# A change to a kernel

A Trainium2 kernel in raw Bass. Each change is traced through the code before it is run; then its result is given, and at the end why.

## The inputs

From the reference program:

~~~python
kernel_name = 'mk_gnn_preln_d1_gnn_r8_6d69e6'
~~~

The reference program's inputs, by name, type and shape:

~~~text
x: float32 [6250, 64]
src: int32 [200000]
dst: int32 [200000]
edge_attr_8: float32 [200000, 8]
L0_gnn_pp_W1: float32 [64, 64]
L0_gnn_pp_b1: float32 [64]
L0_gnn_pp_W2: float32 [64, 64]
L0_gnn_pp_b2: float32 [64]
L0_gnn_pi_W1: float32 [128, 64]
L0_gnn_pi_b1: float32 [64]
L0_gnn_pi_W2: float32 [64, 64]
L0_gnn_pi_b2: float32 [64]
L0_gnn_pi_W3: float32 [64, 512]
L0_gnn_ii_W1: float32 [64, 64]
L0_gnn_ii_b1: float32 [64]
L0_gnn_ii_W2: float32 [64, 64]
L0_gnn_ii_b2: float32 [64]
~~~

## The kernel

This version passes the check below. Parts that the changes do not touch are left out, as marked.

~~~python
from contextlib import ExitStack
import numpy as np
import concourse.bass as bass
from concourse import mybir
def program(nc, x, src, dst, edge_attr, pp_W1, pp_b1, pp_W2, pp_b2, pi_W1, pi_b1, pi_W2, pi_b2, pi_W3,
            ii_W1, ii_b1, ii_W2, ii_b2, out, u_tab, v_tab, loc_tab):
    f32, i32, u32, bf16 = mybir.dt.float32, mybir.dt.int32, mybir.dt.uint32, mybir.dt.bfloat16
    ALU, ACT, AX = mybir.AluOpType, mybir.ActivationFunctionType, mybir.AxisListType
    N, D = x.shape
    E, NB = edge_attr.shape
    P = 128
    EPS = 1e-5
    NPP = 50
    NP = N // NPP
    PAIRS = NPP // 2
    CHUNKS = [(q, min(4, PAIRS - q)) for q in range(0, PAIRS, 4)]
    HALVES = [(q, min(2, PAIRS - q)) for q in range(0, PAIRS, 2)]
    HPC = 2
    TILES = 4
    GE = P * TILES
    UN = 4
    NG = -(-E // (GE * UN)) * UN
    ITERS = NG // UN
    FULL = E // GE
    PART = (E - FULL * GE) // TILES
    RB = 4
    RQ = NG // RB
    W = 64
    BW = 512
    NBLK = -(-N // BW)
    F = NB * D
    FC = F // P
    NBT = TILES * NB
    QT = P // TILES
    PASSES = [1, 4, ITERS // 2]
    AHEAD = 2
    CUTS = [0, UN * PASSES[1] + AHEAD, UN * PASSES[2] + AHEAD, FULL]
    assert NP * NPP == N and RQ * RB == NG and RQ <= P and PART * TILES + FULL * GE == E and F == FC * P
    assert 3 * NB <= QT and 2 * D == P and 2 * W == P
    ctx = ExitStack()
    with ctx:
        def sb(name, shape, dt=f32):
            return ctx.enter_context(nc.sbuf_tensor(name, shape, dt))
        def sem(name):
            return ctx.enter_context(nc.semaphore(name))
        def sems(name, n):
            return [sem(f"{name}{i}") for i in range(n)]
        x_sb = sb("x_sb", [NP, NPP * D])
        basis = sb("basis", [P, (NG + 2) * NBT])
        src_e = sb("src_e", [P, (NG + UN) * TILES], i32)
        dst_e = sb("dst_e", [P, NG * TILES])
        loc_e = sb("loc_e", [P, NG * TILES])
        base_row = sb("base_row", [1, NG], i32)
# ... lines 54 to 56 left out
        iota_f = sb("iota_f", [P, BW])
        iota_i = sb("iota_i", [P, 2], i32)
        iota_p = sb("iota_p", [P, 1])
        iota_8 = sb("iota_8", [P, 1])
        spread = sb("spread", [P, NB, D], bf16)
        g_sb = sb("g_sb", [P, FC, D])
        w_out = sb("w_out", [D + 1, D])
        z_bias = sb("z_bias", [P, 1])
        s_bias = sb("s_bias", [P, 1])
# ... lines 66 to 68 left out
        u_rows = sb("u_rows", [P, UN, TILES, D])
# ... lines 70 to 80 left out
        tt_sb = sb("tt_sb", [P, 2, 2 * P])
# ... lines 82 to 91 left out
        wt = sb("wt", [D, 3, D])
        a12 = sb("a12", [D, 2, D])
        w3t = sb("w3t", [D, F])
# ... lines 95 to 97 left out
        uvw = sb("uvw", [P, 2, P])
        stats = sb("stats", [NP, 6, NPP])
        h_t = sb("h_t", [P, 2, 4 * NP])
        a_t = sb("a_t", [P, 2, 4 * NP])
        u_out = sb("u_out", [NP, 2, 4, D])
        v_parts = sb("v_parts", [NP, 2, 4, 3, D], bf16)
        v_rest = sb("v_rest", [NP, 2, 4, D])
        rowst = sb("rowst", [RQ, 4, RB])
        span1 = sb("span1", [1, 1])
        base_f = sb("base_f", [1, NG])
        ones1 = sb("ones1", [1, P])
        loc_rows = sb("loc_rows", [RQ, RB, TILES, P], bf16)
        src_rows = sb("src_rows", [RQ, RB, GE])
        dst_rows = sb("dst_rows", [RQ, RB, GE])
        src_raw = src_rows[:, :, :].bitcast(i32)
        dst_raw = dst_rows[:, :, :].bitcast(i32)
        dst_cut = st_sb[0:RQ, :, :]
        node_area = o_sb[0:NP, :, :, :].rearrange("p a c e -> p (a c e)")
        xn = node_area[:, 0:NPP * D].rearrange("p (i d) -> p i d", d=D)
        bn = node_area[:, NPP * D:NPP * (D + 6)].rearrange("p (i s) -> p i s", s=6)
        hot_blk = o_sb[:, 1, :, :]
        spread_ps = ctx.enter_context(nc.psum_tensor("spread_ps", [P, TILES, FC * P], f32))
        bank = [spread_ps[:, i, :] for i in range(TILES)] + [
            ctx.enter_context(nc.psum_tensor(f"bank{i}", [P, 512], f32))[:, :] for i in range(TILES, 8)]
# ... lines 122 to 126 left out
        weights_in = sem("weights_in")
        padded = sem("padded")
        zeroed = sem("zeroed")
        consts = sem("consts")
        rows_in = sem("rows_in")
        rows_f = sem("rows_f")
        basis_in = sems("basis_in", 3)
        ln = sem("ln")
        sq_done = sem("sq_done")
        normed_v = sem("normed_v")
        prep = sem("prep")
        wprep_pe = sem("wprep_pe")
        wprep_dve = sem("wprep_dve")
        ht_ps_ready = sem("ht_ps_ready")
        ht_ready = sem("ht_ready")
        a_ps_ready = sem("a_ps_ready")
        a_ready = sem("a_ready")
        uv_ps_ready = sem("uv_ps_ready")
        v_first = sem("v_first")
        v_rested = sem("v_rested")
        uv_ready = sem("uv_ready")
        v_split = sem("v_split")
        tables_out = sems("tables_out", 2)
        loc_out = sem("loc_out")
        cols_ps = sem("cols_ps")
        cols_read = sem("cols_read")
        flag_ready = sem("flag_ready")
        held = sem("held")
        idx_ready = sems("idx_ready", UN)
        u_in = sems("u_in", UN)
# ... lines 157 to 173 left out
        tt_ready = sems("tt_ready", UN)
        t_ps_ready = sems("t_ps_ready", UN)
# ... lines 176 to 197 left out
        def slot(u, lag):
            return (u - lag) % UN
        def count(it, u, lag):
            return it + 2 + (u - lag) // UN
        def dma_count(it, u, lag):
            return it + 1 + (u - lag) // UN
        def has(u, lag, first, last):
            return (not first or u >= lag) and (not last or u < lag)
        N_TAB = [16 * len(HALVES[i::2]) * 2 for i in range(2)]
        N_WEIGHT_DMAS = 17
        @block.sync
        def _(sp):
# ... lines 210 to 219 left out
                             idx[FULL * GE:E].rearrange("(q e) -> q e", q=1)).then_inc(rows_in, 16)
            bv = basis[:, :].rearrange("p (g f) -> p g f", f=NBT)
            def load_basis(k):
                lo, hi = CUTS[k:k + 2]
                sp.dma_start(bv[:, lo:hi, :], edge_attr[lo * GE:hi * GE, :].rearrange(
                    "(g p j) b -> p g (j b)", p=P, j=TILES)).then_inc(basis_in[k], 16)
            load_basis(0)
            sp.wait_ge(prep, 9)
            sp.dma_start(loc_tab.rearrange("(b q) e -> q b e", b=RB),
                         loc_rows[:, :, :, :].rearrange("q b j p -> q b (j p)")).then_inc(loc_out, 16)
            u_v = u_tab.rearrange("(p i) d -> p i d", i=NPP)
            v_v = v_tab.rearrange("(p i) w d -> p i (w d)", i=NPP)
            for h, (q0, n) in enumerate(HALVES):
                sp.wait_ge(uv_ready, h + 1)
                sp.dma_start(u_v[:, 2 * q0:2 * (q0 + n), :], u_out[:, h % 2, 0:2 * n, :]).then_inc(
                    tables_out[h % 2], 16)
                sp.wait_ge(v_split, h + 1)
                sp.dma_start(v_v[:, 2 * q0:2 * (q0 + n), :],
                             v_parts[:, h % 2, 0:2 * n, :, :].rearrange("p i w d -> p i (w d)")
                             ).then_inc(tables_out[h % 2], 16)
            sp.wait_ge(tables_out[0], N_TAB[0])
            sp.wait_ge(tables_out[1], N_TAB[1])
            sp.wait_ge(loc_out, 16)
            sp.wait_ge(cols_read, 2 * TILES + 3)
            sp.wait_ge(flag_ready, 1)
            is_fast = sp.value_load(fast[0:1, 0:1], min_val=0, max_val=1)
            def body(it, first, last):
                for u in range(UN):
                    if has(u, 0, first, last):
                        start = sp.value_load(base_row[0:1, bass.ds(it * UN + u, 1)], min_val=0, max_val=N - W)
                        if not first:
                            sp.wait_ge(hot_t_ready[u], count(it, u, UN))
                        sp.dma_start(loc_bc[:, u, :], loc_tab[bass.ds(it * UN + u, 1), :].to_broadcast(
                            [P, GE])).then_inc(loc_in[u], 16)
                        if not first:
                            sp.wait_ge(vt_ready[u], count(it, u, UN))
                        sp.dma_start(v_win[0:W, u, :, :], v_tab[bass.ds(start, W), 0:2, :]).then_inc(v_in[u], 16)
                        sp.dma_start(v_win[W:P, u, 0, :], v_tab[bass.ds(start, W), 2, :]).then_inc(v_in[u], 16)
            with sp.If(is_fast):
                body(0, True, False)
                load_basis(1)
                load_basis(2)
                sp.dma_start(bv[0:PART, FULL, :], edge_attr[FULL * GE:E, :].rearrange(
                    "(p j) b -> p (j b)", j=TILES)).then_inc(basis_in[2], 16)
                with sp.Fori(1, ITERS) as it:
                    body(it, False, False)
            with sp.Else():
                load_basis(1)
                load_basis(2)
                sp.dma_start(bv[0:PART, FULL, :], edge_attr[FULL * GE:E, :].rearrange(
                    "(p j) b -> p (j b)", j=TILES)).then_inc(basis_in[2], 16)
            ov = out.rearrange("(p i) d -> p (i d)", i=NPP)
            half = 24 * D
            sp.wait_ge(y_ready, 3)
# ... lines 274 to 278 left out
        def _(pool):
# ... lines 280 to 289 left out
            nc.gpsimd.memset(uvw[:], 0.0)
            nc.gpsimd.iota(iota_i[:, 0:1], pattern=[[0, 1]], base=0, channel_multiplier=1)
            pool.drain().then_inc(consts, 1)
            nc.gpsimd.iota(iota_f[:], pattern=[[1, BW]], base=0, channel_multiplier=0,
                           allow_small_or_imprecise_dtypes=True)
            nc.gpsimd.memset(v_win[:], 0.0)
            nc.gpsimd.memset(b_parts[:], 0.0)
            nc.gpsimd.memset(t_sb[:], 1.0)
            nc.gpsimd.memset(src_e[:, NG * TILES:], 0)
            nc.gpsimd.memset(acc[:], 0.0)
            pool.drain().then_inc(consts, 1)
            pool.wait_ge(tables_out[0], N_TAB[0])
            pool.wait_ge(tables_out[1], N_TAB[1])
            pool.wait_ge(flag_ready, 1)
            is_fast = pool.value_load(fast[0:1, 0:1], min_val=0, max_val=1)
            def body(it, first, last):
                for u in range(UN):
                    if has(u, 0, first, last):
                        pool.wait_ge(idx_ready[u], dma_count(it, u, 0))
                        if not first:
                            pool.wait_ge(ut_ps_ready[u], count(it, u, UN))
                        pool.sem_inc(held, 1)
                        for j in range(TILES):
                            pool.indirect_dma_start(
                                out=u_rows[:, u, j, :], out_offset=None, in_=u_tab[:, :],
                                in_offset=bass.IndirectOffsetOnAxis(ap=idx_u[:, u, j:j + 1].bitcast(u32), axis=0),
                            ).then_inc(u_in[u], 16)
# ... lines 317 to 335 left out
        def _(act):
# ... lines 337 to 346 left out
            act.wait_ge(padded, 1)
            act.dma_start(w1[0:D, 0:D], pp_W1).then_inc(weights_in, 16)
            act.dma_start(w1[D:P, D:P], pp_W1).then_inc(weights_in, 16)
            act.wait_ge(rows_in, 96)
            nc.scalar.copy(dst_rows[:, :, :], dst_raw).then_inc(rows_f, 1)
            act.wait_ge(ln, 5)
            nc.scalar.activation(stats[:, 4, :], stats[:, 3, :], ACT.Sqrt).then_inc(sq_done, 1)
            nc.scalar.copy(src_rows[:, :, :], src_raw).then_inc(rows_f, 1)
            def u_v_rows(h):
                n = HALVES[h][1]
                uv = bank[3 + h % 2][0:NP, 0:n * 4 * D].rearrange("p (i w d) -> p i w d", w=2, d=D)
                act.wait_ge(uv_ps_ready, h + 1)
                if h >= 2:
                    act.wait_ge(tables_out[h % 2], 32 * (h // 2))
                nc.scalar.copy(v_parts[:, h % 2, 0:2 * n, 0, :], uv[:, :, 1, :]).then_inc(v_first, 1)
                nc.scalar.copy(u_out[:, h % 2, 0:2 * n, :], uv[:, :, 0, :]).then_inc(uv_ready, 1)
            def v_second(h):
                n = HALVES[h][1]
                act.wait_ge(v_rested, h + 1)
                nc.scalar.copy(v_parts[:, h % 2, 0:2 * n, 2, :], v_rest[:, h % 2, 0:2 * n, :]).then_inc(v_first, 1)
            for c in range(len(CHUNKS) + 2):
                if c < len(CHUNKS):
                    n = CHUNKS[c][1] * NP
# ... lines 370 to 384 left out
                        u_v_rows(h)
                        if h >= 1:
                            v_second(h - 1)
            v_second(len(HALVES) - 1)
            act.wait_ge(consts, 3)
            act.wait_ge(flag_ready, 1)
            act.wait_ge(wprep_dve, 6)
            is_fast = act.value_load(fast[0:1, 0:1], min_val=0, max_val=1)
            def tanh_z(r):
                return nc.scalar.activation(tt_sb[:, r, :], z_ps, ACT.Tanh, bias=z_bias[:, 0:1])
# ... lines 395 to 405 left out
            def body(it, first, last):
                for u in range(UN):
                    if has(u, 0, first, last):
                        act.wait_ge(bt_ps_ready[u], count(it, u, 0))
                        if has(u, 2, first, False):
                            act.wait_ge(spread_ready[slot(u, 2)], count(it, u, 2))
                        nc.scalar.copy(bt_sb[:, u % 2, :], bt_ps).then_inc(bt_ready[u], 1)
                        nc.scalar.copy(idx_u[:, u, :], src_e[:, bass.ds(((it + 1) * UN + u) * TILES, TILES)]
                                       ).then_inc(idx_ready[u], 1)
                        if has(u, 2, first, False):
                            act.wait_ge(s2_ready[slot(u, 2)], count(it, u, 2))
                        copy_st(ut_sb[:, u % 2, :]).then_inc(ut_ready[u], 1)
                    if has(u, 2, first, last):
                        k = slot(u, 2)
                        act.wait_ge(z_ready[k], count(it, u, 2))
                        if has(u, 4, first, False):
                            act.wait_ge(t_ps_ready[slot(u, 4)], count(it, u, 4))
                        tanh_z(k % 2).then_inc(tt_ready[k], 1)
                        act.wait_ge(t_ps_ready[k], count(it, u, 2))
                        if has(u, 4, first, False):
                            act.wait_ge(seg_ready[slot(u, 4)], count(it, u, 4))
                        copy_t(k % 2).then_inc(t_ready[k], 1)
# ... lines 428 to 446 left out
        def _(dve):
# ... lines 448 to 475 left out
                    last = nc.vector.tensor_scalar(xn[:, i, :], x3[:, i, :], stats[:, 0, i:i + 1],
                                                   stats[:, 5, i:i + 1], ALU.subtract, ALU.mult)
                last.then_inc(normed_v, 1)
            dve.wait_ge(wprep_pe, 1)
            nc.vector.tensor_copy(wt[:].rearrange("p a d -> p (a d)"), bank[6][0:D, 0:3 * D])
            nc.vector.tensor_copy(w3t[:], bank[7][0:D, :]).then_inc(wprep_dve, 1)
            dve.wait_ge(wprep_pe, 2)
            nc.vector.tensor_copy(a12[:].rearrange("p a d -> p (a d)"), bank[6][0:D, 0:2 * D]).then_inc(wprep_dve, 1)
            dve.wait_ge(wprep_pe, 3)
            nc.vector.tensor_copy(uvw[0:D, 0, :], bank[6][0:D, 128:128 + P])
            nc.vector.tensor_copy(uvw[D:P, 1, :], bank[6][D:P, 128:128 + P]).then_inc(wprep_dve, 1)
            nc.vector.tensor_copy(s_bias[:], bank[6][:, 0:1]).then_inc(wprep_dve, 1)
            nc.vector.tensor_copy(g_sb[:].rearrange("p c d -> p (c d)"), bank[7][:, 0:FC * D]).then_inc(wprep_dve, 1)
            dve.wait_ge(ln, 7)
            dve.wait_ge(consts, 3)
            nc.vector.tensor_scalar(spread[:], iota_f[:, 0:NB].unsqueeze(2).to_broadcast([P, NB, D]), iota_8[:, 0:1], None, ALU.is_equal).then_inc(wprep_dve, 1)
            def split_v(halves):
                for h in halves:
                    n = HALVES[h][1]
                    uv = bank[3 + h % 2][0:NP, 0:n * 4 * D].rearrange("p (i w d) -> p i w d", w=2, d=D)
                    r, parts = v_rest[:, h % 2, 0:2 * n, :], v_parts[:, h % 2, 0:2 * n]
                    dve.wait_ge(v_first, 2 * h + 1)
                    dve.wait_ge(uv_ready, h + 1)
                    nc.vector.tensor_tensor(r, uv[:, :, 1, :], parts[:, :, 0, :], ALU.subtract).then_inc(v_rested, 1)
            def finish_v(halves):
                for h in halves:
                    n = HALVES[h][1]
                    r, parts = v_rest[:, h % 2, 0:2 * n, :], v_parts[:, h % 2, 0:2 * n]
                    dve.wait_ge(v_first, min(2 * h + 3, 2 * len(HALVES)))
                    nc.vector.tensor_tensor(parts[:, :, 1, :], r, parts[:, :, 2, :], ALU.subtract).then_inc(v_split, 1)
            dve.wait_ge(rows_f, 1)
            nc.vector.tensor_reduce(out=rowst[:, 0, :], in_=dst_rows[:], axis=AX.X, op=ALU.min).then_inc(prep, 1)
            nc.vector.scalar_tensor_tensor(out=dst_cut, in0=dst_rows[:], scalar=float(N), in1=dst_rows[:],
                                           op0=ALU.is_lt, op1=ALU.mult).then_inc(prep, 1)
            dve.wait_ge(prep, 2)
            nc.vector.tensor_reduce(out=rowst[:, 1, :], in_=dst_cut, axis=AX.X, op=ALU.max).then_inc(prep, 1)
            nc.vector.tensor_scalar(rowst[:, 2, :], rowst[:, 0, :], float(N - W), None, ALU.min).then_inc(prep, 1)
            dve.wait_ge(prep, 4)
            nc.vector.tensor_tensor(rowst[:, 3, :], rowst[:, 1, :], rowst[:, 2, :], ALU.subtract).then_inc(prep, 1)
            for b in range(RB):
                nc.vector.tensor_scalar(loc_rows[:, b, :, :], dst_rows[:, b, :].rearrange("q (p j) -> q j p", j=TILES),
                                        rowst[:, 2, b:b + 1], None, ALU.subtract).then_inc(prep, 1)
            sv = src_e[:, 0:NG * TILES].rearrange("p (g j) -> p g j", j=TILES)
            dv = dst_e[:, :].rearrange("p (g j) -> p g j", j=TILES)
            for h in range(len(HALVES)):
                split_v([h])
                if h >= 1:
                    finish_v([h - 1])
            finish_v([len(HALVES) - 1])
            for k in range(2 * TILES):
                dve.wait_ge(cols_ps, k + 1)
                dest = (sv if k < TILES else dv)[:, :, k % TILES]
                nc.vector.tensor_copy(dest, bank[6 + k % 2][:, 0:NG]).then_inc(cols_read, 1)
            dve.wait_ge(cols_ps, 2 * TILES + 1)
            nc.vector.tensor_reduce(out=span1[:, 0:1], in_=bank[6][0:1, 0:NG], axis=AX.X,
                                    op=ALU.max).then_inc(cols_read, 1)
            nc.vector.tensor_copy(base_f[:], bank[7][0:1, 0:NG]).then_inc(cols_read, 1)
            dve.wait_ge(cols_read, 2 * TILES + 1)
            nc.vector.tensor_scalar(fast[:], span1[:, 0:1], float(W), None, ALU.is_lt).then_inc(flag_ready, 1)
            nc.vector.tensor_copy(base_row[:], bank[7][0:1, 0:NG]).then_inc(cols_read, 1)
            dve.wait_ge(consts, 3)
            dve.wait_ge(flag_ready, 1)
            is_fast = dve.value_load(fast[0:1, 0:1], min_val=0, max_val=1)
            def window_destinations():
                dve.wait_ge(cols_ps, 2 * TILES + 2)
                nc.vector.tensor_tensor(loc_e[:, :].rearrange("p (g j) -> p g j", j=TILES), dv,
                                        bank[6][:, 0:NG].unsqueeze(2).to_broadcast([P, NG, TILES]),
                                        ALU.subtract).then_inc(cols_read, 1)
                dve.wait_ge(cols_read, 2 * TILES + 4)
            def products(r):
                return nc.vector.tensor_tensor(
                    o_sb[:, r, :, :].rearrange("p c (j e) -> p j c e", j=TILES),
# ... lines 548 to 554 left out
            def split_first(n, s, used):
                parts, _ = split_views(s)
                if used is not None:
                    dve.wait_ge(bt_ps_ready[s + 1], used)
                nc.vector.tensor_copy(parts[:, :, :, 0:NB], split_values(n)).then_inc(part1[s], 1)
            def split_rest(n, s, made):
                parts, left = split_views(s)
                dve.wait_ge(part1[s], made)
                nc.vector.tensor_tensor(left, split_values(n), parts[:, :, :, 0:NB], ALU.subtract
                                        ).then_inc(rest[s], 1)
            def split_second(s, made):
                parts, left = split_views(s)
                dve.wait_ge(rest[s], made)
                nc.vector.tensor_copy(parts[:, :, :, NB:2 * NB], left).then_inc(part2[s], 1)
            def split_third(s, made):
                parts, left = split_views(s)
                dve.wait_ge(part2[s], made)
                nc.vector.tensor_tensor(parts[:, :, :, 2 * NB:3 * NB], left, parts[:, :, :, NB:2 * NB],
                                        ALU.subtract).then_inc(part3[s], 1)
# ... lines 574 to 624 left out
            with dve.If(is_fast):
# ... lines 626 to 629 left out
                    nc.vector.tensor_copy(idx_u[:, k, :], src_e[:, k * TILES:(k + 1) * TILES]
                                          ).then_inc(idx_ready[k], 1)
                window_destinations()
                dve.wait_ge(basis_in[0], 16)
                split_first(0, 0, None)
                split_rest(0, 0, 2)
                split_second(0, 2)
                split_third(0, 2)
                body(0, True, False)
                for k in range(3):
                    if k:
                        dve.wait_ge(basis_in[k], 16 * k)
                    with dve.Fori(PASSES[k], (PASSES + [ITERS])[k + 1]) as it:
                        body(it, False, False)
                body(ITERS, False, True)
                for k in range(UN):
                    dve.wait_ge(acc_done[k], ITERS + 1)
            with dve.Else():
                window_destinations()
                for k in range(3):
                    dve.wait_ge(basis_in[k], 16 * max(k, 1))
                dve.sem_inc(g_seg, 1)
                with dve.Fori(0, NG) as g:
                    nc.vector.tensor_copy(idx_u[:, 0, :], src_e[:, bass.ds(g * TILES, TILES)])
# ... lines 654 to 696 left out
        def _(pe):
            TWICE = (slice(0, D), slice(D, P))
# ... lines 699 to 703 left out
                last = nc.tensor.transpose(bank[7][0:D, b * D:(b + 1) * D],
                                           w3[:].rearrange("k (c b) -> k b c", b=NB)[:, b, :], ident[0:D, 0:D])
            last.then_inc(wprep_pe, 1)
            pe.wait_ge(wprep_dve, 1)
            for k in range(2):
                last = nc.tensor.matmul(bank[6][0:D, k * D:(k + 1) * D], wt[:, 1 + k, :], p2[:], start=True,
                                        stop=True)
            last.then_inc(wprep_pe, 1)
            for c in range(FC):
                nc.tensor.matmul(bank[7][:, c * D:(c + 1) * D], w3t[:, c * P:(c + 1) * P], iw1[:], start=True,
                                 stop=True)
            pe.wait_ge(wprep_dve, 2)
            for half in TWICE:
                const = bank[6][half, 0:1]
                nc.tensor.matmul(const, a12[:, 0, :], b2col[:], start=True, stop=False)
# ... lines 719 to 723 left out
            last.then_inc(wprep_pe, 1)
            def columns(k):
                rows = src_rows if k < TILES else dst_rows
                if k >= 2:
                    pe.wait_ge(cols_read, k - 1)
                for b in range(RB):
                    last = nc.tensor.transpose(
                        bank[6 + k % 2][:, b * RQ:(b + 1) * RQ],
                        rows[:, b, :].rearrange("q (p j) -> q j p", j=TILES)[:, k % TILES, :], ident[0:RQ, 0:RQ])
                last.then_inc(cols_ps, 1)
            for c in range(len(CHUNKS) + 2):
# ... lines 735 to 753 left out
                if c >= 2:
                    k = c - 2
                    pe.wait_ge(a_ready, k + 1)
                    pe.wait_ge(wprep_dve, 5)
                    for h in range(HPC * k, min(HPC * (k + 1), len(HALVES))):
                        q0, n = HALVES[h]
                        if h >= 2:
# ... lines 761 to 765 left out
                                                    a_t[:, k % 2, at:at + NP],
                                                    uvw[:].rearrange("p a c -> p (a c)"), start=True, stop=True)
                        last.then_inc(uv_ps_ready, 1)
            pe.wait_ge(rows_f, 2)
            for k in range(2 * TILES):
                columns(k)
            pe.wait_ge(prep, 5)
            pe.wait_ge(cols_read, 2 * TILES)
            for b in range(RB):
                for r, k in ((3, 6), (2, 7)):
                    last = nc.tensor.transpose(bank[k][0:1, b * RQ:(b + 1) * RQ], rowst[:, r, b:b + 1],
                                               ident[0:RQ, 0:RQ])
            last.then_inc(cols_ps, 1)
            pe.wait_ge(cols_read, 2 * TILES + 2)
            nc.tensor.matmul(bank[6][:, 0:NG], ones1[:], base_f[:], start=True, stop=True).then_inc(cols_ps, 1)
            pe.wait_ge(cols_read, 2 * TILES + 4)
            pe.wait_ge(wprep_dve, 6)
            pe.wait_ge(uv_ready, len(HALVES))
            pe.wait_ge(v_split, len(HALVES))
            pe.wait_ge(consts, 3)
# ... lines 786 to 810 left out
            def t_transposes(r):
                for q in range(2):
                    last = nc.tensor.transpose(t_ps[:, q * P:(q + 1) * P], tt_sb[:, r, q * P:(q + 1) * P], ident[:])
                return last
            def body(it, first, last_pass):
                for u in range(UN):
# ... lines 817 to 842 left out
                                last = nc.tensor.matmul(vt_ps[half, :], v_win[:, u, w, :], hot_t[:, u % 2, :],
                                                        start=(w == 0), stop=(w == 1))
                        last.then_inc(vt_ready[u], 1)
                    if has(u, 2, first, last_pass):
                        k = slot(u, 2)
                        pe.wait_ge(tt_ready[k], count(it, u, 2))
                        t_transposes(k % 2).then_inc(t_ps_ready[k], 1)
                    if has(u, 3, first, last_pass):
                        k = slot(u, 3)
                        pe.wait_ge(t_ready[k], count(it, u, 3))
# ... lines 853 to 856 left out
                            last = nc.tensor.matmul(seg_ps, t_sb[:, k % 2, j, :], hot[:, k, j, :],
                                                    start=(j == 0), stop=(j == TILES - 1))
                        last.then_inc(seg_ready[k], 1)
            with pe.If(is_fast):
                for k in range(UN):
                    for s in (vt_ready, ut_ps_ready, bt_ps_ready, spread_ready, z_ready, t_ps_ready, seg_ready):
                        pe.sem_inc(s[k], 1)
# ... lines 864 to 894 left out
NAMES = ["x", "src", "dst", "edge_attr_8"] + ["L0_gnn_" + n for n in (
    "pp_W1", "pp_b1", "pp_W2", "pp_b2", "pi_W1", "pi_b1", "pi_W2", "pi_b2", "pi_W3", "ii_W1", "ii_b1", "ii_W2",
    "ii_b2")]
def kernel(**inputs):
# ... lines 899 to 902 left out
    aps = [nc.dram_tensor(n, arrays[n].shape, mybir.dt.from_np(arrays[n].dtype), kind="ExternalInput").ap()
# ... lines 904 to 906 left out
    out = nc.dram_tensor("out", (n_nodes, d), f32, kind="ExternalOutput").ap()
    u_tab = nc.dram_tensor("u_tab", (n_nodes, d), f32).ap()
    v_tab = nc.dram_tensor("v_tab", (n_nodes, 3, d), mybir.dt.bfloat16).ap()
    loc_tab = nc.dram_tensor("loc_tab", (392, 512), mybir.dt.bfloat16).ap()
# ... lines 911 to 914 left out
~~~

## The check

Each version is built for the chip and then run in the instruction-level simulator with its race detector on. The run must end, and the outputs must be finite and agree with the reference within bounds. A version can fail by a data race, a semaphore race, a deadlock, NaN or inf, wrong values, a read of memory that it has not written, or a refusal by the build. The simulator fills memory that was never written with NaN and refuses most reads of bytes that still belong to an earlier tile.

## Change 1, to the kernel above

~~~diff
--- before.py
+++ after.py
@@ -32,9 +32,11 @@
     FC = F // P
     NBT = TILES * NB
     QT = P // TILES
-    PASSES = [1, 4, ITERS // 2]
     AHEAD = 2
-    CUTS = [0, UN * PASSES[1] + AHEAD, UN * PASSES[2] + AHEAD, FULL]
+    NR = 4
+    EARLY = 4
+    PIECE = -(-FULL // (len(HALVES) + EARLY))
+    PIECES = [(lo, min(lo + PIECE, FULL)) for lo in range(0, FULL, PIECE)]
     assert NP * NPP == N and RQ * RB == NG and RQ <= P and PART * TILES + FULL * GE == E and F == FC * P
     assert 3 * NB <= QT and 2 * D == P and 2 * W == P
     ctx = ExitStack()
@@ -46,7 +48,7 @@
         def sems(name, n):
             return [sem(f"{name}{i}") for i in range(n)]
         x_sb = sb("x_sb", [NP, NPP * D])
-        basis = sb("basis", [P, (NG + 2) * NBT])
+        basis = sb("basis", [P, (NG + AHEAD) * NBT])
         src_e = sb("src_e", [P, (NG + UN) * TILES], i32)
         dst_e = sb("dst_e", [P, NG * TILES])
         loc_e = sb("loc_e", [P, NG * TILES])
@@ -99,9 +101,9 @@
         stats = sb("stats", [NP, 6, NPP])
         h_t = sb("h_t", [P, 2, 4 * NP])
         a_t = sb("a_t", [P, 2, 4 * NP])
-        u_out = sb("u_out", [NP, 2, 4, D])
-        v_parts = sb("v_parts", [NP, 2, 4, 3, D], bf16)
-        v_rest = sb("v_rest", [NP, 2, 4, D])
+        v_parts = sb("v_parts", [NP, NR, 4, 3, D], bf16)
+        u_out = u_rows[0:NP, 0:NR, 0:4, :]
+        v_rest = tt_sb[0:NP, :, :].rearrange("p r (i d) -> p r i d", d=D)
         rowst = sb("rowst", [RQ, 4, RB])
         span1 = sb("span1", [1, 1])
         base_f = sb("base_f", [1, NG])
@@ -115,6 +117,8 @@
         node_area = o_sb[0:NP, :, :, :].rearrange("p a c e -> p (a c e)")
         xn = node_area[:, 0:NPP * D].rearrange("p (i d) -> p i d", d=D)
         bn = node_area[:, NPP * D:NPP * (D + 6)].rearrange("p (i s) -> p i s", s=6)
+        src_gj = src_e[:, 0:NG * TILES].rearrange("p (g j) -> p g j", j=TILES)
+        dst_gj = dst_e[:, :].rearrange("p (g j) -> p g j", j=TILES)
         hot_blk = o_sb[:, 1, :, :]
         spread_ps = ctx.enter_context(nc.psum_tensor("spread_ps", [P, TILES, FC * P], f32))
         bank = [spread_ps[:, i, :] for i in range(TILES)] + [
@@ -130,13 +134,16 @@
         consts = sem("consts")
         rows_in = sem("rows_in")
         rows_f = sem("rows_f")
-        basis_in = sems("basis_in", 3)
+        rows_cut = sem("rows_cut")
+        basis_in = sem("basis_in")
         ln = sem("ln")
         sq_done = sem("sq_done")
         normed_v = sem("normed_v")
         prep = sem("prep")
         wprep_pe = sem("wprep_pe")
-        wprep_dve = sem("wprep_dve")
+        wprep_act = sem("wprep_act")
+        spread_made = sem("spread_made")
+        loc_made = sem("loc_made")
         ht_ps_ready = sem("ht_ps_ready")
         ht_ready = sem("ht_ready")
         a_ps_ready = sem("a_ps_ready")
@@ -146,10 +153,12 @@
         v_rested = sem("v_rested")
         uv_ready = sem("uv_ready")
         v_split = sem("v_split")
-        tables_out = sems("tables_out", 2)
+        tables_out = sems("tables_out", NR)
         loc_out = sem("loc_out")
         cols_ps = sem("cols_ps")
         cols_read = sem("cols_read")
+        starts_ps = sem("starts_ps")
+        starts_read = sem("starts_read")
         flag_ready = sem("flag_ready")
         held = sem("held")
         idx_ready = sems("idx_ready", UN)
@@ -203,7 +212,7 @@
             return it + 1 + (u - lag) // UN
         def has(u, lag, first, last):
             return (not first or u >= lag) and (not last or u < lag)
-        N_TAB = [16 * len(HALVES[i::2]) * 2 for i in range(2)]
+        N_TAB = [16 * len(HALVES[i::NR]) * 2 for i in range(NR)]
         N_WEIGHT_DMAS = 17
         @block.sync
         def _(sp):
@@ -220,27 +229,34 @@
                              idx[FULL * GE:E].rearrange("(q e) -> q e", q=1)).then_inc(rows_in, 16)
             bv = basis[:, :].rearrange("p (g f) -> p g f", f=NBT)
             def load_basis(k):
-                lo, hi = CUTS[k:k + 2]
+                lo, hi = PIECES[k]
                 sp.dma_start(bv[:, lo:hi, :], edge_attr[lo * GE:hi * GE, :].rearrange(
-                    "(g p j) b -> p g (j b)", p=P, j=TILES)).then_inc(basis_in[k], 16)
-            load_basis(0)
-            sp.wait_ge(prep, 9)
-            sp.dma_start(loc_tab.rearrange("(b q) e -> q b e", b=RB),
-                         loc_rows[:, :, :, :].rearrange("q b j p -> q b (j p)")).then_inc(loc_out, 16)
+                    "(g p j) b -> p g (j b)", p=P, j=TILES)).then_inc(basis_in, 16)
+            sp.wait_ge(weights_in, 16 * N_WEIGHT_DMAS)
+            for k in range(EARLY):
+                load_basis(k)
             u_v = u_tab.rearrange("(p i) d -> p i d", i=NPP)
             v_v = v_tab.rearrange("(p i) w d -> p i (w d)", i=NPP)
             for h, (q0, n) in enumerate(HALVES):
                 sp.wait_ge(uv_ready, h + 1)
-                sp.dma_start(u_v[:, 2 * q0:2 * (q0 + n), :], u_out[:, h % 2, 0:2 * n, :]).then_inc(
-                    tables_out[h % 2], 16)
+                sp.dma_start(u_v[:, 2 * q0:2 * (q0 + n), :], u_out[:, h % NR, 0:2 * n, :]).then_inc(
+                    tables_out[h % NR], 16)
                 sp.wait_ge(v_split, h + 1)
                 sp.dma_start(v_v[:, 2 * q0:2 * (q0 + n), :],
-                             v_parts[:, h % 2, 0:2 * n, :, :].rearrange("p i w d -> p i (w d)")
-                             ).then_inc(tables_out[h % 2], 16)
-            sp.wait_ge(tables_out[0], N_TAB[0])
-            sp.wait_ge(tables_out[1], N_TAB[1])
+                             v_parts[:, h % NR, 0:2 * n, :, :].rearrange("p i w d -> p i (w d)")
+                             ).then_inc(tables_out[h % NR], 16)
+                if EARLY + h < len(PIECES):
+                    load_basis(EARLY + h)
+                if h == len(HALVES) // 2:
+                    sp.wait_ge(loc_made, 1)
+                    sp.dma_start(loc_tab.rearrange("(b q) e -> q b e", b=RB),
+                                 loc_rows[:, :, :, :].rearrange("q b j p -> q b (j p)")).then_inc(loc_out, 16)
+            sp.dma_start(bv[0:PART, FULL, :], edge_attr[FULL * GE:E, :].rearrange(
+                "(p j) b -> p (j b)", j=TILES)).then_inc(basis_in, 16)
+            for i in range(NR):
+                sp.wait_ge(tables_out[i], N_TAB[i])
             sp.wait_ge(loc_out, 16)
-            sp.wait_ge(cols_read, 2 * TILES + 3)
+            sp.wait_ge(starts_read, 3)
             sp.wait_ge(flag_ready, 1)
             is_fast = sp.value_load(fast[0:1, 0:1], min_val=0, max_val=1)
             def body(it, first, last):
@@ -257,17 +273,8 @@
                         sp.dma_start(v_win[W:P, u, 0, :], v_tab[bass.ds(start, W), 2, :]).then_inc(v_in[u], 16)
             with sp.If(is_fast):
                 body(0, True, False)
-                load_basis(1)
-                load_basis(2)
-                sp.dma_start(bv[0:PART, FULL, :], edge_attr[FULL * GE:E, :].rearrange(
-                    "(p j) b -> p (j b)", j=TILES)).then_inc(basis_in[2], 16)
                 with sp.Fori(1, ITERS) as it:
                     body(it, False, False)
-            with sp.Else():
-                load_basis(1)
-                load_basis(2)
-                sp.dma_start(bv[0:PART, FULL, :], edge_attr[FULL * GE:E, :].rearrange(
-                    "(p j) b -> p (j b)", j=TILES)).then_inc(basis_in[2], 16)
             ov = out.rearrange("(p i) d -> p (i d)", i=NPP)
             half = 24 * D
             sp.wait_ge(y_ready, 3)
@@ -290,6 +297,13 @@
             nc.gpsimd.memset(uvw[:], 0.0)
             nc.gpsimd.iota(iota_i[:, 0:1], pattern=[[0, 1]], base=0, channel_multiplier=1)
             pool.drain().then_inc(consts, 1)
+            pool.wait_ge(rows_in, 96)
+            nc.gpsimd.tensor_copy(dst_rows[:, :, :], dst_raw).then_inc(rows_f, 1)
+            pool.wait_ge(rows_f, 1)
+            nc.gpsimd.tensor_scalar(dst_cut, dst_rows[:, :, :], float(N), None, ALU.is_lt).then_inc(rows_cut, 1)
+            pool.wait_ge(rows_cut, 1)
+            nc.gpsimd.tensor_tensor(dst_cut, dst_cut, dst_rows[:, :, :], ALU.mult).then_inc(rows_cut, 1)
+            nc.gpsimd.tensor_copy(src_rows[:, :, :], src_raw).then_inc(rows_f, 1)
             nc.gpsimd.iota(iota_f[:], pattern=[[1, BW]], base=0, channel_multiplier=0,
                            allow_small_or_imprecise_dtypes=True)
             nc.gpsimd.memset(v_win[:], 0.0)
@@ -298,8 +312,13 @@
             nc.gpsimd.memset(src_e[:, NG * TILES:], 0)
             nc.gpsimd.memset(acc[:], 0.0)
             pool.drain().then_inc(consts, 1)
-            pool.wait_ge(tables_out[0], N_TAB[0])
-            pool.wait_ge(tables_out[1], N_TAB[1])
+            pool.wait_ge(prep, 2)
+            for b in range(RB):
+                nc.gpsimd.tensor_scalar(loc_rows[:, b, :, :], dst_rows[:, b, :].rearrange("q (p j) -> q j p", j=TILES),
+                                        rowst[:, 2, b:b + 1], None, ALU.subtract)
+            pool.drain().then_inc(loc_made, 1)
+            for i in range(NR):
+                pool.wait_ge(tables_out[i], N_TAB[i])
             pool.wait_ge(flag_ready, 1)
             is_fast = pool.value_load(fast[0:1, 0:1], min_val=0, max_val=1)
             def body(it, first, last):
@@ -347,23 +366,30 @@
             act.wait_ge(padded, 1)
             act.dma_start(w1[0:D, 0:D], pp_W1).then_inc(weights_in, 16)
             act.dma_start(w1[D:P, D:P], pp_W1).then_inc(weights_in, 16)
-            act.wait_ge(rows_in, 96)
-            nc.scalar.copy(dst_rows[:, :, :], dst_raw).then_inc(rows_f, 1)
             act.wait_ge(ln, 5)
             nc.scalar.activation(stats[:, 4, :], stats[:, 3, :], ACT.Sqrt).then_inc(sq_done, 1)
-            nc.scalar.copy(src_rows[:, :, :], src_raw).then_inc(rows_f, 1)
+            act.wait_ge(wprep_pe, 1)
+            nc.scalar.copy(wt[:].rearrange("p a d -> p (a d)"), bank[6][0:D, 0:3 * D])
+            nc.scalar.copy(w3t[:], bank[7][0:D, :]).then_inc(wprep_act, 1)
+            act.wait_ge(wprep_pe, 2)
+            nc.scalar.copy(a12[:].rearrange("p a d -> p (a d)"), bank[6][0:D, 0:2 * D]).then_inc(wprep_act, 1)
+            act.wait_ge(wprep_pe, 3)
+            nc.scalar.copy(uvw[0:D, 0, :], bank[6][0:D, 128:128 + P])
+            nc.scalar.copy(uvw[D:P, 1, :], bank[6][D:P, 128:128 + P])
+            nc.scalar.copy(s_bias[:], bank[6][:, 0:1])
+            nc.scalar.copy(g_sb[:].rearrange("p c d -> p (c d)"), bank[7][:, 0:FC * D]).then_inc(wprep_act, 1)
             def u_v_rows(h):
                 n = HALVES[h][1]
                 uv = bank[3 + h % 2][0:NP, 0:n * 4 * D].rearrange("p (i w d) -> p i w d", w=2, d=D)
                 act.wait_ge(uv_ps_ready, h + 1)
-                if h >= 2:
-                    act.wait_ge(tables_out[h % 2], 32 * (h // 2))
-                nc.scalar.copy(v_parts[:, h % 2, 0:2 * n, 0, :], uv[:, :, 1, :]).then_inc(v_first, 1)
-                nc.scalar.copy(u_out[:, h % 2, 0:2 * n, :], uv[:, :, 0, :]).then_inc(uv_ready, 1)
+                if h >= NR:
+                    act.wait_ge(tables_out[h % NR], 32 * (h // NR))
+                nc.scalar.copy(v_parts[:, h % NR, 0:2 * n, 0, :], uv[:, :, 1, :]).then_inc(v_first, 1)
+                nc.scalar.copy(u_out[:, h % NR, 0:2 * n, :], uv[:, :, 0, :]).then_inc(uv_ready, 1)
             def v_second(h):
                 n = HALVES[h][1]
                 act.wait_ge(v_rested, h + 1)
-                nc.scalar.copy(v_parts[:, h % 2, 0:2 * n, 2, :], v_rest[:, h % 2, 0:2 * n, :]).then_inc(v_first, 1)
+                nc.scalar.copy(v_parts[:, h % NR, 0:2 * n, 2, :], v_rest[:, h % 2, 0:2 * n, :]).then_inc(v_first, 1)
             for c in range(len(CHUNKS) + 2):
                 if c < len(CHUNKS):
                     n = CHUNKS[c][1] * NP
@@ -385,10 +411,13 @@
                         u_v_rows(h)
                         if h >= 1:
                             v_second(h - 1)
+                    for k in range(2 * (c - 2), min(2 * (c - 1), 2 * TILES)):
+                        act.wait_ge(cols_ps, k + 1)
+                        dest = (src_gj if k < TILES else dst_gj)[:, :, k % TILES]
+                        nc.scalar.copy(dest, bank[6 + k % 2][:, 0:NG]).then_inc(cols_read, 1)
             v_second(len(HALVES) - 1)
             act.wait_ge(consts, 3)
             act.wait_ge(flag_ready, 1)
-            act.wait_ge(wprep_dve, 6)
             is_fast = act.value_load(fast[0:1, 0:1], min_val=0, max_val=1)
             def tanh_z(r):
                 return nc.scalar.activation(tt_sb[:, r, :], z_ps, ACT.Tanh, bias=z_bias[:, 0:1])
@@ -476,72 +505,56 @@
                     last = nc.vector.tensor_scalar(xn[:, i, :], x3[:, i, :], stats[:, 0, i:i + 1],
                                                    stats[:, 5, i:i + 1], ALU.subtract, ALU.mult)
                 last.then_inc(normed_v, 1)
-            dve.wait_ge(wprep_pe, 1)
-            nc.vector.tensor_copy(wt[:].rearrange("p a d -> p (a d)"), bank[6][0:D, 0:3 * D])
-            nc.vector.tensor_copy(w3t[:], bank[7][0:D, :]).then_inc(wprep_dve, 1)
-            dve.wait_ge(wprep_pe, 2)
-            nc.vector.tensor_copy(a12[:].rearrange("p a d -> p (a d)"), bank[6][0:D, 0:2 * D]).then_inc(wprep_dve, 1)
-            dve.wait_ge(wprep_pe, 3)
-            nc.vector.tensor_copy(uvw[0:D, 0, :], bank[6][0:D, 128:128 + P])
-            nc.vector.tensor_copy(uvw[D:P, 1, :], bank[6][D:P, 128:128 + P]).then_inc(wprep_dve, 1)
-            nc.vector.tensor_copy(s_bias[:], bank[6][:, 0:1]).then_inc(wprep_dve, 1)
-            nc.vector.tensor_copy(g_sb[:].rearrange("p c d -> p (c d)"), bank[7][:, 0:FC * D]).then_inc(wprep_dve, 1)
             dve.wait_ge(ln, 7)
             dve.wait_ge(consts, 3)
-            nc.vector.tensor_scalar(spread[:], iota_f[:, 0:NB].unsqueeze(2).to_broadcast([P, NB, D]), iota_8[:, 0:1], None, ALU.is_equal).then_inc(wprep_dve, 1)
+            nc.vector.tensor_scalar(spread[:], iota_f[:, 0:NB].unsqueeze(2).to_broadcast([P, NB, D]),
+                                    iota_8[:, 0:1], None, ALU.is_equal).then_inc(spread_made, 1)
             def split_v(halves):
                 for h in halves:
                     n = HALVES[h][1]
                     uv = bank[3 + h % 2][0:NP, 0:n * 4 * D].rearrange("p (i w d) -> p i w d", w=2, d=D)
-                    r, parts = v_rest[:, h % 2, 0:2 * n, :], v_parts[:, h % 2, 0:2 * n]
+                    r, parts = v_rest[:, h % 2, 0:2 * n, :], v_parts[:, h % NR, 0:2 * n]
                     dve.wait_ge(v_first, 2 * h + 1)
                     dve.wait_ge(uv_ready, h + 1)
+                    if h >= 2:
+                        dve.wait_ge(v_split, h - 1)
                     nc.vector.tensor_tensor(r, uv[:, :, 1, :], parts[:, :, 0, :], ALU.subtract).then_inc(v_rested, 1)
             def finish_v(halves):
                 for h in halves:
                     n = HALVES[h][1]
-                    r, parts = v_rest[:, h % 2, 0:2 * n, :], v_parts[:, h % 2, 0:2 * n]
+                    r, parts = v_rest[:, h % 2, 0:2 * n, :], v_parts[:, h % NR, 0:2 * n]
                     dve.wait_ge(v_first, min(2 * h + 3, 2 * len(HALVES)))
                     nc.vector.tensor_tensor(parts[:, :, 1, :], r, parts[:, :, 2, :], ALU.subtract).then_inc(v_split, 1)
             dve.wait_ge(rows_f, 1)
             nc.vector.tensor_reduce(out=rowst[:, 0, :], in_=dst_rows[:], axis=AX.X, op=ALU.min).then_inc(prep, 1)
-            nc.vector.scalar_tensor_tensor(out=dst_cut, in0=dst_rows[:], scalar=float(N), in1=dst_rows[:],
-                                           op0=ALU.is_lt, op1=ALU.mult).then_inc(prep, 1)
-            dve.wait_ge(prep, 2)
+            dve.wait_ge(prep, 1)
+            nc.vector.tensor_scalar(rowst[:, 2, :], rowst[:, 0, :], float(N - W), None, ALU.min).then_inc(prep, 1)
+            dve.wait_ge(rows_cut, 2)
             nc.vector.tensor_reduce(out=rowst[:, 1, :], in_=dst_cut, axis=AX.X, op=ALU.max).then_inc(prep, 1)
-            nc.vector.tensor_scalar(rowst[:, 2, :], rowst[:, 0, :], float(N - W), None, ALU.min).then_inc(prep, 1)
-            dve.wait_ge(prep, 4)
+            dve.wait_ge(prep, 3)
             nc.vector.tensor_tensor(rowst[:, 3, :], rowst[:, 1, :], rowst[:, 2, :], ALU.subtract).then_inc(prep, 1)
-            for b in range(RB):
-                nc.vector.tensor_scalar(loc_rows[:, b, :, :], dst_rows[:, b, :].rearrange("q (p j) -> q j p", j=TILES),
-                                        rowst[:, 2, b:b + 1], None, ALU.subtract).then_inc(prep, 1)
-            sv = src_e[:, 0:NG * TILES].rearrange("p (g j) -> p g j", j=TILES)
-            dv = dst_e[:, :].rearrange("p (g j) -> p g j", j=TILES)
             for h in range(len(HALVES)):
                 split_v([h])
                 if h >= 1:
                     finish_v([h - 1])
             finish_v([len(HALVES) - 1])
-            for k in range(2 * TILES):
-                dve.wait_ge(cols_ps, k + 1)
-                dest = (sv if k < TILES else dv)[:, :, k % TILES]
-                nc.vector.tensor_copy(dest, bank[6 + k % 2][:, 0:NG]).then_inc(cols_read, 1)
-            dve.wait_ge(cols_ps, 2 * TILES + 1)
+            dve.wait_ge(starts_ps, 1)
             nc.vector.tensor_reduce(out=span1[:, 0:1], in_=bank[6][0:1, 0:NG], axis=AX.X,
-                                    op=ALU.max).then_inc(cols_read, 1)
-            nc.vector.tensor_copy(base_f[:], bank[7][0:1, 0:NG]).then_inc(cols_read, 1)
-            dve.wait_ge(cols_read, 2 * TILES + 1)
+                                    op=ALU.max).then_inc(starts_read, 1)
+            nc.vector.tensor_copy(base_f[:], bank[7][0:1, 0:NG]).then_inc(starts_read, 1)
+            dve.wait_ge(starts_read, 1)
             nc.vector.tensor_scalar(fast[:], span1[:, 0:1], float(W), None, ALU.is_lt).then_inc(flag_ready, 1)
-            nc.vector.tensor_copy(base_row[:], bank[7][0:1, 0:NG]).then_inc(cols_read, 1)
+            nc.vector.tensor_copy(base_row[:], bank[7][0:1, 0:NG]).then_inc(starts_read, 1)
             dve.wait_ge(consts, 3)
             dve.wait_ge(flag_ready, 1)
+            dve.wait_ge(cols_read, 2 * TILES)
             is_fast = dve.value_load(fast[0:1, 0:1], min_val=0, max_val=1)
             def window_destinations():
-                dve.wait_ge(cols_ps, 2 * TILES + 2)
-                nc.vector.tensor_tensor(loc_e[:, :].rearrange("p (g j) -> p g j", j=TILES), dv,
+                dve.wait_ge(starts_ps, 2)
+                nc.vector.tensor_tensor(loc_e[:, :].rearrange("p (g j) -> p g j", j=TILES), dst_gj,
                                         bank[6][:, 0:NG].unsqueeze(2).to_broadcast([P, NG, TILES]),
-                                        ALU.subtract).then_inc(cols_read, 1)
-                dve.wait_ge(cols_read, 2 * TILES + 4)
+                                        ALU.subtract).then_inc(starts_read, 1)
+                dve.wait_ge(starts_read, 4)
             def products(r):
                 return nc.vector.tensor_tensor(
                     o_sb[:, r, :, :].rearrange("p c (j e) -> p j c e", j=TILES),
@@ -630,24 +643,20 @@
                     nc.vector.tensor_copy(idx_u[:, k, :], src_e[:, k * TILES:(k + 1) * TILES]
                                           ).then_inc(idx_ready[k], 1)
                 window_destinations()
-                dve.wait_ge(basis_in[0], 16)
+                dve.wait_ge(basis_in, 16 * (len(PIECES) + 1))
                 split_first(0, 0, None)
                 split_rest(0, 0, 2)
                 split_second(0, 2)
                 split_third(0, 2)
                 body(0, True, False)
-                for k in range(3):
-                    if k:
-                        dve.wait_ge(basis_in[k], 16 * k)
-                    with dve.Fori(PASSES[k], (PASSES + [ITERS])[k + 1]) as it:
-                        body(it, False, False)
+                with dve.Fori(1, ITERS) as it:
+                    body(it, False, False)
                 body(ITERS, False, True)
                 for k in range(UN):
                     dve.wait_ge(acc_done[k], ITERS + 1)
             with dve.Else():
                 window_destinations()
-                for k in range(3):
-                    dve.wait_ge(basis_in[k], 16 * max(k, 1))
+                dve.wait_ge(basis_in, 16 * (len(PIECES) + 1))
                 dve.sem_inc(g_seg, 1)
                 with dve.Fori(0, NG) as g:
                     nc.vector.tensor_copy(idx_u[:, 0, :], src_e[:, bass.ds(g * TILES, TILES)])
@@ -704,7 +713,7 @@
                 last = nc.tensor.transpose(bank[7][0:D, b * D:(b + 1) * D],
                                            w3[:].rearrange("k (c b) -> k b c", b=NB)[:, b, :], ident[0:D, 0:D])
             last.then_inc(wprep_pe, 1)
-            pe.wait_ge(wprep_dve, 1)
+            pe.wait_ge(wprep_act, 1)
             for k in range(2):
                 last = nc.tensor.matmul(bank[6][0:D, k * D:(k + 1) * D], wt[:, 1 + k, :], p2[:], start=True,
                                         stop=True)
@@ -712,7 +721,7 @@
             for c in range(FC):
                 nc.tensor.matmul(bank[7][:, c * D:(c + 1) * D], w3t[:, c * P:(c + 1) * P], iw1[:], start=True,
                                  stop=True)
-            pe.wait_ge(wprep_dve, 2)
+            pe.wait_ge(wprep_act, 2)
             for half in TWICE:
                 const = bank[6][half, 0:1]
                 nc.tensor.matmul(const, a12[:, 0, :], b2col[:], start=True, stop=False)
@@ -724,6 +733,7 @@
             last.then_inc(wprep_pe, 1)
             def columns(k):
                 rows = src_rows if k < TILES else dst_rows
+                pe.wait_ge(rows_f, 2)
                 if k >= 2:
                     pe.wait_ge(cols_read, k - 1)
                 for b in range(RB):
@@ -754,7 +764,7 @@
                 if c >= 2:
                     k = c - 2
                     pe.wait_ge(a_ready, k + 1)
-                    pe.wait_ge(wprep_dve, 5)
+                    pe.wait_ge(wprep_act, 3)
                     for h in range(HPC * k, min(HPC * (k + 1), len(HALVES))):
                         q0, n = HALVES[h]
                         if h >= 2:
@@ -766,20 +776,19 @@
                                                     a_t[:, k % 2, at:at + NP],
                                                     uvw[:].rearrange("p a c -> p (a c)"), start=True, stop=True)
                         last.then_inc(uv_ps_ready, 1)
-            pe.wait_ge(rows_f, 2)
-            for k in range(2 * TILES):
-                columns(k)
-            pe.wait_ge(prep, 5)
+                    for k in range(2 * (c - 2), min(2 * (c - 1), 2 * TILES)):
+                        columns(k)
+            pe.wait_ge(prep, 4)
             pe.wait_ge(cols_read, 2 * TILES)
             for b in range(RB):
                 for r, k in ((3, 6), (2, 7)):
                     last = nc.tensor.transpose(bank[k][0:1, b * RQ:(b + 1) * RQ], rowst[:, r, b:b + 1],
                                                ident[0:RQ, 0:RQ])
-            last.then_inc(cols_ps, 1)
-            pe.wait_ge(cols_read, 2 * TILES + 2)
-            nc.tensor.matmul(bank[6][:, 0:NG], ones1[:], base_f[:], start=True, stop=True).then_inc(cols_ps, 1)
-            pe.wait_ge(cols_read, 2 * TILES + 4)
-            pe.wait_ge(wprep_dve, 6)
+            last.then_inc(starts_ps, 1)
+            pe.wait_ge(starts_read, 2)
+            nc.tensor.matmul(bank[6][:, 0:NG], ones1[:], base_f[:], start=True, stop=True).then_inc(starts_ps, 1)
+            pe.wait_ge(starts_read, 4)
+            pe.wait_ge(spread_made, 1)
             pe.wait_ge(uv_ready, len(HALVES))
             pe.wait_ge(v_split, len(HALVES))
             pe.wait_ge(consts, 3)
@@ -843,10 +852,6 @@
                                 last = nc.tensor.matmul(vt_ps[half, :], v_win[:, u, w, :], hot_t[:, u % 2, :],
                                                         start=(w == 0), stop=(w == 1))
                         last.then_inc(vt_ready[u], 1)
-                    if has(u, 2, first, last_pass):
-                        k = slot(u, 2)
-                        pe.wait_ge(tt_ready[k], count(it, u, 2))
-                        t_transposes(k % 2).then_inc(t_ps_ready[k], 1)
                     if has(u, 3, first, last_pass):
                         k = slot(u, 3)
                         pe.wait_ge(t_ready[k], count(it, u, 3))
@@ -857,6 +862,10 @@
                             last = nc.tensor.matmul(seg_ps, t_sb[:, k % 2, j, :], hot[:, k, j, :],
                                                     start=(j == 0), stop=(j == TILES - 1))
                         last.then_inc(seg_ready[k], 1)
+                    if has(u, 2, first, last_pass):
+                        k = slot(u, 2)
+                        pe.wait_ge(tt_ready[k], count(it, u, 2))
+                        t_transposes(k % 2).then_inc(t_ps_ready[k], 1)
             with pe.If(is_fast):
                 for k in range(UN):
                     for s in (vt_ready, ut_ps_ready, bt_ps_ready, spread_ready, z_ready, t_ps_ready, seg_ready):
~~~

### Trace

**1. Hunks in order.**
- Constants: PASSES and CUTS go; NR=4, EARLY=4, PIECE and PIECES come.
- Buffers: `basis` is `NG + AHEAD` (still +2); `v_parts` has 4 slots; `u_out` becomes a view of `u_rows`, `v_rest` a view of `tt_sb`; `src_gj` and `dst_gj` are views.
- Semaphores: one `basis_in`, four `tables_out`, new `rows_cut`, `wprep_act`, `spread_made`, `loc_made`, `starts_ps`, `starts_read`.
- SP: basis pieces between table stores; the `loc_tab` store moves.
- Pool: row conversions, cut, `loc_rows`.
- ACT: weight copies from banks 6 and 7, column copies.
- DVE: those copies leave; `split_v` gains a wait.
- PE: `columns` inside the chunk loop; `t_transposes` after the segment matmuls.

**2. Numbers.** `loc_tab` is (392, 512), so NG=392, RQ=98, ITERS=98. PAIRS=25 gives 13 HALVES and 7 CHUNKS. FULL lies just below 392; with 390, PIECE = ceil(390/17) = 23 and there are 17 pieces. Four go early and h=0..12 load pieces 4..16, so every piece is loaded. The partial DMA makes 18, matching `16 * (len(PIECES) + 1)`. That wait takes the sum of all increments, so no subset can meet it.

**3. Is the basis tail DMA ordered after whatever fills the rest of that region?** The filler is left out. Before that DMA, SP has waited on `uv_ready` 13 (ACT), `v_split` 13 (DVE) and `loc_made` (Pool, after a drain). Earlier setup work on any of those three engines is therefore ordered before it. The early pieces wait on `weights_in`, whose 17 DMAs do not depend on SP's later work.

**4. Store slots.** ACT at h=4 waits `tables_out[0]` ≥ 32, at h=12 ≥ 96. Stores on slot 0 before h=12 are h=0,4,8, two DMAs each: 96. The next store on that slot waits `uv_ready` 13, so no later increment can fill the count. N_TAB[0] = 16·4·2 = 128 and the others are 96, as issued.

**5. Does `u_out` inside `u_rows` collide with the gathers?** Slots and tiles are 4 by 4 by D, so the shape fits. Pool waits all four N_TAB totals before its body, so the store DMAs have read `u_out` by then.

**6. `v_rest` inside `tt_sb`.** 2·P = 256 = 4·64, so the rearrange fits. ACT's `tanh_z` needs a `z_ready` from PE's body, and PE first waits `v_split` 13, which follows both readers of `v_rest`. Within setup, `split_v(2)` rewrites slot 0. The added wait `v_split` ≥ 1 is `finish_v(0)`, which had waited `v_first` ≥ 3. ACT's increments run u_v_rows(0)=1, u_v_rows(1)=2, v_second(0)=3, so ACT's read is done too. For the last half, min(27, 26)=26 is v_second(12). `split_v(h)` is issued after `finish_v(h-2)`, so its new wait cannot block itself.

**7. Pool conversions.** `dst_rows` is converted in place at equal element size after `rows_in` 96. Pool waits `rows_f` 1, then `rows_cut` 1, between dependent instructions, which the Trainium skill's GPSIMD page requires where cores may read stale bytes. All operands are SBUF, so the rule that Pool cannot reach PSUM is kept. DVE reduces `dst_cut` after `rows_cut` 2; PE reads both row tensors after `rows_f` 2. `rowst[:, 2]` is prep 2: min is 1, clamp is 2, max is 3, span is 4. Pool waits 2 and PE waits 4, so both are served. The third `consts` increment now follows the conversions, which need only input DMAs, so DVE's `consts` 3 wait has no cycle.

**8. SP's wait on `loc_made` at h=6.** Pool reaches `loc_rows` before its `tables_out` waits and needs only prep 2. DVE gives prep 2 before `split_v(0)`. SP's pause delays its later stores and basis loads, none of which `loc_made` needs, so no loop forms.

**9. Weight copies on ACT.** PE's first group gives `wprep_pe` 1; ACT copies and gives `wprep_act` 1; PE overwrites banks 6 and 7 only then. `a12` gives 2 before PE's `const` matmuls, and the last copy gives 3. PE waits 3 before uv matmuls and columns, so bank 6 and 7 reads end first. ACT is strict FIFO, so the last increment follows `uvw` and `s_bias`. Is the `uvw` memset before ACT's write? Pool's drain after it increments `consts`; ACT reaches the copies through `ln` 5 and `wprep_pe` 3, whose producers' earlier waits are left out. This stays a small unknown.

**10. Interleaved columns.** c=2..5 handle k=0..7; c=6..8 give empty ranges. At c=3, `columns(2)` waits `cols_read` 1, given by ACT at c=2 after `cols_ps` 1. ACT at c=2 first does v_second(0), which needs `split_v(0)`, itself dependent on u_v_rows(0). No wait runs forward. ACT's `dest` views write `src_e` and `dst_e`; DVE waits `cols_read` 8 before using either. Does the chunk loop use bank 6 or 7 elsewhere? Those lines are left out. The old loop began after `wprep_pe` 3 with the DVE evacuation awaited only at c=2, which suggests that its early stages avoid these banks.

**11. Starts.** span is `starts_read` 1, `base_f` 2, `base_row` 3, `loc_e` 4. PE overwrites bank 6 after 2, when span has been read. SP loads `base_row` after 3. That increment also follows DVE's `consts` 3, so the `v_win` memset still precedes SP's loads.

**12. Removed waits.** `wprep_dve` 6 covered `spread` and `g_sb`. PE now waits `spread_made` and had `wprep_act` 3; ACT itself wrote `g_sb` and `s_bias`, and later waits on PE work that followed `wprep_act` 3.

**13. PE reorder.** At u, PE waits `t_ready` for u−3, which ACT gives in its step u−1 after `t_ps_ready` of u−3, given in PE's step u−1. Then `tt_ready` for u−2 needs ACT's step u, whose older `t_ps_ready` u−4 is done. Trip u=2 has no segment work and the last pass u=2 has no transpose, so both ends close. `t_ps` is rewritten after the copy of u−3. New overlap: segment matmuls of u−3 can run during `tanh_z` of u−2, a conflict only if `seg_ps` and `z_ps` share a bank. The bank map is left out and nothing printed shows sharing.

**14. Space.** `u_out` and `v_rest` free 2048 bytes each and `v_parts` adds 3072, so SBUF use shrinks.

**15. Forecast.** No printed line breaks an order or a count. The riskiest new access is `v_rest` in `tt_sb`, closed by `dve.wait_ge(v_split, h - 1)` and PE's wait on `v_split`. What remains is unseen bank sharing and the `uvw` ordering; a race there would be the likely failure. A pass is expected.

Verdict before the run: it passes the check (chance of passing: 75 in 100).

### Result

The version passed the check.

## Why change 1 passed

A near version failed with a data race:

~~~text
RaceCondition: Single-core race (core 0)
WRITE(tt_sb) without proper synchronization with prior op READ(tt_sb) which is DVE instruction #121, but this WRITE is only synchronized with DVE instructions through #120.
Prior Instruction I-1103 : DVE TensorTensor wait:S[v_first]>=3 out=[dt.bfloat16@v_parts_set+64:[[3072, 125], [192, 4], [1, 64]]] in=[dt.float32@tt_sb_set:[[512, 125], [1, 256]], dt.bfloat16@v_parts_set+128:[[3072, 125], [192, 4], [1, 64]]] op=AluOpType.subtract  update:S[v_split]++1
[cut]
~~~

From that version to this one:

~~~diff
--- before.py
+++ after.py
@@ -517,4 +517,6 @@
                     dve.wait_ge(v_first, 2 * h + 1)
                     dve.wait_ge(uv_ready, h + 1)
+                    if h >= 2:
+                        dve.wait_ge(v_split, h - 1)
                     nc.vector.tensor_tensor(r, uv[:, :, 1, :], parts[:, :, 0, :], ALU.subtract).then_inc(v_rested, 1)
             def finish_v(halves):
~~~

The easiest break is the two-slot `v_rest`, indexed `h % 2` while `v_parts` moves to `NR` = 4 slots. `split_v(2)` writes the slot that `finish_v(0)` reads.

In the kernel before the change, `act.wait_ge(tables_out[h % 2], 32 * (h // 2))` ordered this indirectly: the awaited stores included the V store of half h-2, which SP issued after `sp.wait_ge(v_split, h + 1)`. With `NR` = 4 that ACT wait starts at h = 4 and covers only half h-4.

The added `dve.wait_ge(v_split, h - 1)` orders it directly. At h = 2 it needs `v_split` 1, given by `finish_v(0)`. That instruction waited `v_first` 3, so ACT's `v_second(0)` read is done too.

The near version lacks exactly this wait. Its message names the read: I-1103, a subtract over `tt_sb` waiting `v_first` 3, which fits `finish_v(0)`. The writer is not printed; likely it is `split_v(2)`. Its `v_first` 5 reaches back, through ACT's `v_second(1)` and `v_rested` 2, to `split_v(1)`, likely #120, but not to #121.

The rule comes from the message and the repair together: a later DVE write needs a synchronized order after an earlier DVE read. Whether the near version would corrupt data on a chip is not run.

The trace in hindsight. The forecast was right. Step 6 decided it: it traced `v_first` 1, 2, 3 and closed the reuse with `v_split` 1, the very wait whose absence failed in the near version. It did not say that the old `tables_out[h % 2]` wait had supplied that order before.



Step 3 rested on a left-out filler of `basis`, step 9 on left-out producers before the `uvw` write, step 10 on a guess about banks 6 and 7 in the chunk loop, and step 13 on an unseen bank map. The pass settles these doubts for the simulator's checks only, not for the chip.

To carry over. When a change deepens one buffer's rotation but leaves a companion buffer at two slots, check whether the old slot wait also protected the companion, and find the direct wait that now orders its last read before the next write, even on the same engine.
